# A change to a kernel

A Trainium2 kernel in raw Bass. Each change is traced through the code before it is run; then its result is given, and at the end why.

## The inputs

From the reference program:

~~~python
kernel_name = 'mk_decoder_postln_d1_seqx_r8_ba56e5'
~~~

The reference program's inputs, by name, type and shape:

~~~text
x: float32 [16, 128, 128]
ctx_1024: float32 [16, 128, 128]
L0_attn_W_in: float32 [512, 128]
L0_attn_b_in: float32 [512]
L0_attn_conv_w: float32 [256, 1, 3]
L0_attn_conv_b: float32 [256]
L0_attn_W_x: float32 [96, 256]
L0_attn_W_dt: float32 [256, 64]
L0_attn_b_dt: float32 [256]
L0_attn_A_log: float32 [256, 16]
L0_attn_W_out: float32 [128, 256]
L0_attn_b_out: float32 [128]
L0_xattn_Wq: float32 [128, 128]
L0_xattn_Wk: float32 [128, 128]
L0_xattn_Wv: float32 [128, 128]
L0_xattn_Wo: float32 [128, 128]
L0_ffn_w1: float32 [128, 512]
L0_ffn_b1: float32 [512]
L0_ffn_w2: float32 [512, 128]
L0_ffn_b2: float32 [128]
~~~

## The kernel

This version passes the check below. Parts that the changes do not touch are left out, as marked.

~~~python
from contextlib import ExitStack
import concourse.bass as bass
from concourse import mybir
ALU = mybir.AluOpType
ACT = mybir.ActivationFunctionType
AX = mybir.AxisListType
F32 = mybir.dt.float32
BF16 = mybir.dt.bfloat16
# ... lines 9 to 20 stand in the diff
    "probT_psum": 8, "probT_sb": 8, "pv_psum": 8, "rsum_ready": 1, "ctx_ready": 1,
    "ctxv_psum": 1, "ctxv_sb": 1, "oproj_psum": 1,
    "sum2_ready": 1, "stats2": 2, "carried2": 1, "moments2": 2, "lnvar2": 1, "rguess2": 1, "newton2": 2, "rstd2": 1, "x2_ready": 2,
    "x2T_psum": 1, "x2T_sb": 1, "h_psum": 2, "h_scaled": 4, "h_round": 1, "h_knot": 1, "h_negfrac": 1,
    "gelu_lo": 1, "gelu_hi": 1, "slope_ready": 1, "interp_ready": 1, "gelu_sum": 1, "hq_ready": 1,
    "ffn_psum": 2, "ffn_biased": 1, "ffn_round": 1,
# ... lines 27 to 33 stand in the diff
    DI = NBLK * P
    NST = A_log.shape[2]
    RANK = WdtT.shape[0]
    CHUNK = 32
    PB = 2
    T = PB * L
    NP = NB // PB
    NG = NST // 4
    UNITS = NG * PB
# ... lines 43 to 48 stand in the diff
    RND = 1.5 * 2.0 ** 23
    KNOT = 64.0
    RND_KNOT = RND * KNOT
    assert L == P and D == P and DI == 256 and NP % 2 == 0
    with ExitStack() as ctx:
        def sb(name, shape, dt=F32):
            return ctx.enter_context(nc.sbuf_tensor(name, shape, dt))
        def bank(name):
            return ctx.enter_context(nc.psum_tensor(name, [P, 512], F32))
        S = {n: ctx.enter_context(nc.semaphore(n)) for n in PER_PAIR}
        weights_loaded = ctx.enter_context(nc.semaphore("weights_loaded"))
        consts_ready = ctx.enter_context(nc.semaphore("consts_ready"))
        zeros_ready = ctx.enter_context(nc.semaphore("zeros_ready"))
        aexp_ready = ctx.enter_context(nc.semaphore("aexp_ready"))
        def due(name, i, count):
            return i * PER_PAIR[name] + count
        def known(i):
# ... lines 66 to 75 stand in the diff
        Aexp_sb = sb("Aexp_sb", [P, NBLK, NST])
        A_sb = sb("A_sb", [P, NBLK, NST])
        Wout_sb = sb("Wout_sb", [P, NBLK, D])
        bout_sb = sb("bout_sb", [P, D])
        Wq_sb = sb("Wq_sb", [P, D])
        Wk_sb = sb("Wk_sb", [P, D])
# ... lines 82 to 86 left out
        w2_sb = sb("w2_sb", [P, NF, D])
        b2_sb = sb("b2_sb", [P, D])
        b2s_sb = sb("b2s_sb", [P, D])
        ident = sb("ident", [P, P])
        ident_h = sb("ident_h", [P, P], BF16)
# ... lines 92 to 97 stand in the diff
        eps_b = sb("eps_b", [P, 1])
        ones_b = sb("ones_b", [P, 1])
        xT_sb = sb("xT_sb", [P, T])
        xtok = sb("xtok", [P, PB, D])
        xbias = sb("xbias", [P, PB, D])
        ctxT_sb = sb("ctxT_sb", [P, T])
        xcs = sb("xcs", [P, NBLK, PB, L + 2])
        cva = sb("cva", [P, NBLK, PB, L])
# ... lines 106 to 115 stand in the diff
        wz = sb("wz", [P, NBLK * T])
        lw = sb("lw", [P, NBLK * T])
        cz = sb("cz", [P, NBLK * T])
        mz = sb("mz", [P, NBLK * T])
        delta = [sb(f"delta{k}", [P, NBLK, T]) for k in range(2)]
        du = sb("du", [P, NBLK, T])
        duT = [sb(f"duT{k}", [P, PB, DI]) for k in range(2)]
# ... lines 123 to 132 stand in the diff
        moments = {k: sb(f"moments_{k}", [P, PB, 2]) for k in (1, 2, 3)}
        lnvar = {k: sb(f"lnvar_{k}", [P, PB]) for k in (1, 2, 3)}
        rguess = {k: sb(f"rguess_{k}", [P, PB]) for k in (1, 2, 3)}
        newt = {k: sb(f"newt_{k}", [P, 2, PB]) for k in (1, 2, 3)}
        rstd = {k: sb(f"rstd_{k}", [P, PB]) for k in (1, 2, 3)}
        x1T_sb = sb("x1T_sb", [P, T])
        kT_sb = sb("kT_sb", [P, T])
        q_sb = sb("q_sb", [P, T])
        kbd = sb("kbd", [P, PB, H, L])
# ... lines 142 to 156 left out
        gs = sb("gs", [P, NF * T])
        hq = sb("hq", [P, NF, T])
# ... lines 159 to 179 stand in the diff
        ATT = [38 + j + j // 3 for j in range(8)]
        def plan(*steps):
            slots = {}
# ... lines 183 to 197 stand in the diff
                turn(2 * g + 3, 1)
                turn(2 * g + 4, 0)
            for i in (NP - 1, NP, NP + 1):
                turn(i, i % 2)
# ... lines 202 to 244 left out
        def _(pe):
            mm = pe.matmul
            pe.wait_ge(weights_loaded, ALL_WEIGHTS)
            pe.wait_ge(consts_ready, CONSTS)
            def input_terms(i, par, n, db):
                pe.wait_ge(S["duT_sb"], due("duT_sb", i, 1))
                pe.wait_ge(S["diag_ready"], due("diag_ready", i, n + 1))
                if n > 0:
                    pe.wait_ge(S["state_ready"], due("state_ready", i, 2 * (n - 1) + db + 1))
                elif not known(i) or i > 0:
# ... lines 255 to 294 stand in the diff
                    pe.wait_ge(S["u_ready"], due("u_ready", i, 1))
# ... lines 296 to 308 stand in the diff
                    pe.wait_ge(S["bc_sb"], due("bc_sb", i, 1))
                    for db in range(NBLK):
                        last = mm(PM[:, db * T:(db + 1) * T], Wdt_sb[:, db * P:(db + 1) * P], dlt_sb[:],
                                  start=True, stop=True)
                    last.then_inc(S["z_psum"], 1)
                if step == "duT":
                    pe.wait_ge(S["du_ready"], due("du_ready", i, 1))
                    if not known(i) or i >= 3:
# ... lines 317 to 319 left out
                    for b in range(PB):
                        for db in range(NBLK):
# ... lines 322 to 346 stand in the diff
                                  start=True, stop=True)
# ... lines 348 to 355 stand in the diff
                if step == "q":
                    pe.wait_ge(S["x1T_sb"], due("x1T_sb", i, 1))
                    mm(PX[:, 0:T], Wq_sb[:], x1T_sb[:], start=True, stop=True).then_inc(S["q_psum"], 1)
                if step == "scores":
                    j, (b, hg) = arg, divmod(arg, HG)
# ... lines 361 to 368 left out
                    for h in range(4):
                        last = mm(SC[j % 2][:, h * L:(h + 1) * L], ident_h[:], mask_h[:], start=False, stop=(h == 3))
                    last.then_inc(S["scores_psum"], 1)
                if step == "probT":
                    j = arg
                    pe.wait_ge(S["prob_ready"], due("prob_ready", i, 4 * j + 4))
                    for h in range(4):
                        last = pe.transpose(SC[j % 2][:, h * L:(h + 1) * L], prob[j % 2][:, h, :], ident[:])
                    last.then_inc(S["probT_psum"], 1)
                if step == "pv":
                    j, (b, hg) = arg, divmod(arg, HG)
                    pe.wait_ge(S["probT_sb"], due("probT_sb", i, j + 1))
                    for h in range(4):
                        c = (b * H + 4 * hg + h) * (HD + 1)
                        last = mm(PX[:, c:c + HD + 1], probT[j % 2][:, h, :], vaug[:, b, 4 * hg + h, :],
                                  start=True, stop=True)
                    last.then_inc(S["pv_psum"], 1)
# ... lines 386 to 392 stand in the diff
                        last = pe.transpose(PM[:, b * L:(b + 1) * L], ctxv[:, b].rearrange("p h e -> p (h e)"), ident[:])
                    last.then_inc(S["ctxv_psum"], 1)
                if step == "oproj":
                    pe.wait_ge(S["ctxv_sb"], due("ctxv_sb", i, 1))
                    for b in range(PB):
                        last = mm(PM[:, b * D:(b + 1) * D], ctxvT[:, b * L:(b + 1) * L], Wo_sb[:], start=True, stop=True)
                    last.then_inc(S["oproj_psum"], 1)
                if step == "x2T":
# ... lines 401 to 403 left out
                    for b in range(PB):
                        last = pe.transpose(PM[:, b * L:(b + 1) * L], x2[:, b, :], ident[:])
                    last.then_inc(S["x2T_psum"], 1)
                if step == "hidden":
# ... lines 408 to 410 left out
                    for m in range(2):
                        f = 2 * k + m
                        last = mm(SC[k][:, m * T:(m + 1) * T], w1_sb[:, f * P:(f + 1) * P], x2T_sb[:],
                                  start=True, stop=True)
                    last.then_inc(S["h_psum"], 1)
                if step == "down":
# ... lines 417 to 436 stand in the diff
            EXP_LN = "natural_log_exp_and_others"
            act.preload_act_table_set(EXP_LN)
            act.wait_ge(weights_loaded, ALL_WEIGHTS)
            act.wait_ge(zeros_ready, ZEROS)
            fn(Aexp_sb[:], Alog_sb[:], ACT.Exp).then_inc(aexp_ready, 1)
            act.wait_ge(consts_ready, CONSTS)
# ... lines 443 to 447 left out
            def do(step, arg, i, par):
                if step == "decay":
                    ng, db, half = arg
# ... lines 451 to 453 left out
                    src = delta[par][:, db, :].rearrange("p (b c t) -> p b c t", b=PB, t=CHUNK)
                    for m in (2 * half, 2 * half + 1):
                        dst = decay[:, db, ng, :, m, :].rearrange("p b (c t) -> p b c t", t=CHUNK)
                        fn(dst[:, :, :, 1:], src[:, :, :, 1:], ACT.Exp,
                           scale=A_sb[:, db, 4 * ng + m:4 * ng + m + 1]).then_inc(S["decay_ready"], 1)
                if step == "xc_sb":
                    act.wait_ge(S["xc_psum"], due("xc_psum", i, 1))
                    if not known(i) or i > 0:
                        act.wait_ge(S["conv_done"], due("conv_done", i - 1, 2))
                    for db in range(NBLK):
# ... lines 464 to 479 stand in the diff
                if step == "softplus":
                    act.wait_ge(S["z_psum"], due("z_psum", i, 1))
                    if not known(i) or i > 0:
                        act.wait_ge(S["delta_ready"], due("delta_ready", i - 1, 1))
                    for db in range(NBLK):
                        fn(az[:, db, :], PM[:, db * T:(db + 1) * T], ACT.Abs, bias=bdt_sb[:, db:db + 1])\
# ... lines 486 to 490 left out
                    fn(ez[:], az[:].rearrange("p a t -> p (a t)"), ACT.Exp, scale=-1.0).then_inc(S["e_ready"], 1)
                if step == "ln":
                    act.wait_ge(S["w_ready"], due("w_ready", i, 1))
                    fn(lw[:], wz[:], ACT.Ln).then_inc(S["lnw_ready"], 1)
# ... lines 495 to 503 stand in the diff
                    act.wait_ge(S["kv_psum"], due("kv_psum", i, 1))
                    fn(kT_sb[:], PX[:, 0:T], ACT.Copy).then_inc(S["kT_sb"], 1)
                    fn(vaug[:, :, :, 0:HD], PX[:, T:2 * T].rearrange("p (b h e) -> p b h e", b=PB, h=H),
                       ACT.Copy).then_inc(S["v_sb"], 1)
                if step == "x1T":
                    act.wait_ge(S["x1T_psum"], due("x1T_psum", i, 1))
                    fn(x1T_sb[:], PX[:, 0:T], ACT.Copy).then_inc(S["x1T_sb"], 1)
# ... lines 511 to 531 left out
                if step == "hidden":
                    k = arg
                    act.wait_ge(S["h_psum"], due("h_psum", i, k + 1))
                    for m in range(2):
                        f = 2 * k + m
                        fn(hs[:, f * T:(f + 1) * T], SC[k][:, m * T:(m + 1) * T], ACT.Identity,
                           bias=b1s_sb[:, f:f + 1], scale=FIX).then_inc(S["h_scaled"], 1)
                if step == "gelu":
                    act.wait_ge(S["h_knot"], due("h_knot", i, 1))
                    fn(ga[:], hk[:], ACT.Gelu, bias=g_lo[:, 0:1], scale=1.0 / FIX).then_inc(S["gelu_lo"], 1)
                    fn(gb[:], hk[:], ACT.Gelu, bias=g_hi[:, 0:1], scale=1.0 / FIX).then_inc(S["gelu_hi"], 1)
                    act.preload_act_table_set(EXP_LN)
            run(act, plan(
# ... lines 545 to 562 stand in the diff
            gp.wait_ge(weights_loaded, ALL_WEIGHTS)
            gp.wait_ge(zeros_ready, ZEROS)
            def do(step, arg, i, par):
                if step == "softplus":
                    ones = ones_b[:].to_broadcast([P, NBLK * T])
                    gp.wait_ge(S["e_ready"], due("e_ready", i, 1))
                    gp.tensor_tensor(wz[:], ez[:], ones, ALU.add).then_inc(S["w_ready"], 1)
                    gp.wait_ge(S["w_ready"], due("w_ready", i, 1))
                    gp.tensor_tensor(mz[:], wz[:], ones, ALU.subtract).then_inc(S["corr_ready"], 1)
                    gp.wait_ge(S["corr_ready"], due("corr_ready", i, 1))
                    gp.tensor_tensor(cz[:], mz[:], ez[:], ALU.subtract).then_inc(S["log1p_ready"], 1)
                    gp.wait_ge(S["log1p_ready"], due("log1p_ready", i, 1))
                    gp.wait_ge(S["z_used"], due("z_used", i, 4))
                    gp.tensor_tensor(mz[:], rz[:].rearrange("p a t -> p (a t)"), cz[:], ALU.subtract)\
                        .then_inc(S["delta_part"], 1)
                if step == "delta":
                    gp.wait_ge(S["delta_part"], due("delta_part", i, 1))
                    gp.wait_ge(S["lnw_ready"], due("lnw_ready", i, 1))
                    gp.tensor_tensor(delta[par][:].rearrange("p a t -> p (a t)"), mz[:], lw[:], ALU.add)\
                        .then_inc(S["delta_ready"], 1)
                    gp.wait_ge(S["delta_ready"], due("delta_ready", i, 1))
                    gp.wait_ge(S["u_ready"], due("u_ready", i, 1))
# ... lines 585 to 590 stand in the diff
                    if n >= 2:
                        gp.wait_ge(S["dbu_psum"], due("dbu_psum", i, 2 * (n - 2) + 2))
                    elif not known(i) or i > 0:
                        gp.wait_ge(S["dbu_psum"], due("dbu_psum", i - 1, 2 * (n + 6) + 2))
                    gp.tensor_tensor(diag[n % 2][:], ident[:].unsqueeze(1).to_broadcast([P, 4, L]),
                                     bc[par][:, b, 4 * ng:4 * ng + 4].unsqueeze(2).to_broadcast([P, 4, L]),
                                     ALU.mult).then_inc(S["diag_ready"], 1)
                if step == "xbias":
                    gp.wait_ge(S["xtok_loaded"], due("xtok_loaded", i, 16))
                    if not known(i) or i > 0:
                        gp.wait_ge(S["sum1_ready"], due("sum1_ready", i - 1, 1))
                    gp.tensor_tensor(xbias[:], xtok[:], bout_sb[:].unsqueeze(1).to_broadcast([P, PB, D]),
                                     ALU.add).then_inc(S["xbias_ready"], 1)
                if step == "kbd":
                    b, hg = divmod(arg, HG)
                    gp.wait_ge(S["kT_sb"], due("kT_sb", i, 1))
                    gp.tensor_tensor(kbd[:, b, 4 * hg:4 * hg + 4, :],
                                     kT_sb[:, b * L:(b + 1) * L].unsqueeze(1).to_broadcast([P, 4, L]),
# ... lines 609 to 617 stand in the diff
            ve.wait_ge(weights_loaded, ALL_WEIGHTS)
            ts(b1s_sb[:], b1_sb[:], FIX, None, ALU.mult).then_inc(consts_ready, 1)
# ... lines 620 to 625 stand in the diff
            ve.wait_ge(consts_ready, CONSTS)
            def moments_of(k, i, src):
                for b in range(PB):
                    ve.bn_stats(stats[k][:, b, :], src[:, b, :]).then_inc(S[f"stats{k}"], 1)
# ... lines 630 to 633 left out
            def normalise(k, i, src, dst):
# ... lines 635 to 641 left out
                stt(rstd[k][:], newt[k][:, 1, :], 1.5, rguess[k][:], ALU.add, ALU.mult).then_inc(S[f"rstd{k}"], 1)
                ve.wait_ge(S[f"rstd{k}"], due(f"rstd{k}", i, 1))
                for b in range(PB):
                    ts(dst[:, b, :], src[:, b, :], moments[k][:, b, 0:1], rstd[k][:, b:b + 1], ALU.subtract,
                       ALU.mult).then_inc(S[f"x{k}_ready"], 1)
            def scan(i, n, db):
# ... lines 648 to 678 stand in the diff
                        ts(cva[:, db], xcs[:, db, :, 2:L + 2], cw_sb[:, db, 2:3], cb_sb[:, db:db + 1], ALU.mult,
                           ALU.add).then_inc(S["conv_a"], 1)
                    for db in range(NBLK):
                        ve.wait_ge(S["conv_a"], due("conv_a", i, db + 1))
                        stt(cvb[:, db], xcs[:, db, :, 1:L + 1], cw_sb[:, db, 1:2], cva[:, db], ALU.mult,
                            ALU.add).then_inc(S["conv_b"], 1)
                    for db in range(NBLK):
# ... lines 686 to 707 stand in the diff
                    tt(sum1[:].rearrange("p b c -> p (b c)"), PX[:, 0:PB * D], xbias[:].rearrange("p b c -> p (b c)"),
                       ALU.add).then_inc(S["sum1_ready"], 1)
                    ve.wait_ge(S["sum1_ready"], due("sum1_ready", i, 1))
                    moments_of(1, i, sum1)
                if step == "x1":
# ... lines 713 to 756 left out
                if step == "sum3":
# ... lines 758 to 763 left out
                    stt(sum3[:], fr[:], 1.0 / FIX, x2[:], ALU.mult, ALU.add).then_inc(S["sum3_ready"], 1)
                    ve.wait_ge(S["sum3_ready"], due("sum3_ready", i, 1))
                    moments_of(3, i, sum3)
                if step == "x3":
                    if not known(i) or i > 0:
# ... lines 769 to 780 stand in the diff
    from concourse import mybir as _mybir
    from concourse.bass_utils import run_bass_kernel_spmd
    g = {k: np.asarray(v) for k, v in inputs.items()}
    P = 128
    def cols(v):
        return v.reshape((v.shape[0] // P, P) + v.shape[1:]).swapaxes(0, 1)
    x, c = g["x"], g["ctx_1024"]
    NB, L, D = x.shape
    H, HD = 16, 8
    arrays = {
        "x": x,
        "xT": x.transpose(2, 0, 1).reshape(D, NB // 2, 2 * L),
# ... lines 793 to 799 stand in the diff
        "WdtT": g["L0_attn_W_dt"].T,
        "b_dt": cols(g["L0_attn_b_dt"]),
        "A_log": cols(g["L0_attn_A_log"]),
        "WoutT": cols(g["L0_attn_W_out"].T),
        "b_out": g["L0_attn_b_out"],
# ... lines 805 to 807 left out
        "WoT": g["L0_xattn_Wo"].T,
        "w1": g["L0_ffn_w1"],
        "b1": cols(g["L0_ffn_b1"]),
        "w2": cols(g["L0_ffn_w2"]),
        "b2": g["L0_ffn_b2"],
# ... lines 813 to 818 stand in the diff
    for name, a in arrays.items():
        a = np.ascontiguousarray(a)
        feed[f"in_{name}"] = a
        args.append(nc.dram_tensor(f"in_{name}", a.shape, _mybir.dt.from_np(a.dtype), kind="ExternalInput").ap())
    out = nc.dram_tensor("out_x", x.shape, _mybir.dt.float32, kind="ExternalOutput").ap()
# ... lines 824 to 826 left out
~~~

## The check

Each version is built for the chip and then run in the instruction-level simulator with its race detector on. The run must end, and the outputs must be finite and agree with the reference within bounds. A version can fail by a data race, a semaphore race, a deadlock, NaN or inf, wrong values, a read of memory that it has not written, or a refusal by the build. The simulator fills memory that was never written with NaN and refuses most reads of bytes that still belong to an earlier tile.

## Change 1, to the kernel above

~~~diff
--- before.py
+++ after.py
@@ -9,12 +9,13 @@
 PER_PAIR = {
     "xT_loaded": 16, "xtok_loaded": 16, "ctxT_loaded": 16, "out_stored": 16,
     "xc_psum": 1, "xc_sb": 2, "conv_a": 2, "conv_b": 2, "conv_done": 2, "u_ready": 1,
-    "res_psum": 1, "res_biased": 1, "gate_ready": 1,
+    "res_psum": 1, "gate_ready": 2,
     "xp_psum": 1, "dlt_sb": 1, "bc_sb": 1, "z_psum": 1, "z_used": 4, "e_ready": 1, "w_ready": 1,
     "lnw_ready": 1, "corr_ready": 1, "log1p_ready": 1, "delta_part": 1, "delta_ready": 1, "du_ready": 1,
-    "duT_psum": 1, "duT_sb": 1,
-    "decay_ready": 32, "diag_ready": 8, "dbu_psum": 16, "state_ready": 16, "stateT_psum": 16, "y_acc": 32,
-    "y_summed": 1, "y_gated": 1, "yT_psum": 1, "yT_sb": 1, "xbias_ready": 1, "proj_psum": 1,
+    "duT_psum": 1, "duT_sb": 1, "c_psum": 1, "c_sb": 1, "c_high": 1, "c_rest": 1, "c_mid": 1, "c_split": 2,
+    "decay_ready": 32, "diag_ready": 8, "dbu_psum": 16, "state_ready": 16,
+    "cbc_psum": 8, "prod_ready": 16, "y_acc": 8,
+    "y_gated": 1, "xbias_ready": 1, "proj_psum": 1,
     "sum1_ready": 1, "stats1": 2, "carried1": 1, "moments1": 2, "lnvar1": 1, "rguess1": 1, "newton1": 2, "rstd1": 1, "x1_ready": 2,
     "x1T_psum": 1, "x1T_sb": 1, "kv_psum": 1, "kT_sb": 1, "v_sb": 1, "q_psum": 1, "q_sb": 1,
     "kbd_ready": 8, "scores_psum": 8, "max_ready": 8, "nmax_ready": 8, "prob_ready": 32,
@@ -27,7 +28,8 @@
     "sum3_ready": 1, "stats3": 2, "carried3": 1, "moments3": 2, "lnvar3": 1, "rguess3": 1, "newton3": 2, "rstd3": 1, "x3_ready": 2,
 }
 def decoder_kernel(nc, x, xT, ctxT, WinT, bin_conv, bin_gate, conv_w, conv_b, WxT, WdtT, b_dt, A_log, WoutT,
-                   b_out, WqT, WkT, WvT, WoT, w1, b1, w2, b2, ident_in, mask_in, headmask_in, out):
+                   b_out, WqT, WkT, WvT, WoT, w1, b1, w2, b2, ident_in, mask_in, headmask_in, staterows_in,
+                   out):
     NB, L, D = x.shape
     P = 128
     NBLK = 2
@@ -43,6 +45,7 @@
     H, HD = 16, 8
     HG = H // 4
     NF = w1.shape[1] // P
+    C3 = 3 * 2 * NST
     SCALE = float(HD) ** -0.5
     EPS = 1e-5
     FIX = 256.0
@@ -66,10 +69,11 @@
             return isinstance(i, int)
         Win_sb = sb("Win_sb", [P, 2 * DI])
         bconv_in = sb("bconv_in", [P, NBLK])
-        bgate_in = sb("bgate_in", [P, DI])
+        bgate_in = sb("bgate_in", [P, NBLK])
         cw_sb = sb("cw_sb", [P, NBLK, 3])
         cb_sb = sb("cb_sb", [P, NBLK])
         Wx_sb = sb("Wx_sb", [P, NBLK, RANK + 2 * NST])
+        Wx3_sb = sb("Wx3_sb", [P, NBLK, 3, 2 * NST])
         Wdt_sb = sb("Wdt_sb", [RANK, DI])
         bdt_sb = sb("bdt_sb", [P, NBLK])
         Alog_sb = sb("Alog_sb", [P, NBLK, NST])
@@ -92,6 +96,9 @@
         mask_f = sb("mask_f", [P, P])
         mask_h = sb("mask_h", [P, P], BF16)
         hmask = sb("hmask", [P, H])
+        srow = sb("srow", [C3, NST])
+        sel_h = sb("sel_h", [C3, NST, P], BF16)
+        zero_h = sb("zero_h", [C3, P], BF16)
         g_lo = sb("g_lo", [P, 1])
         g_hi = sb("g_hi", [P, 1])
         wait_carrier = sb("wait_carrier", [P, 1])
@@ -106,10 +113,9 @@
         cvb = sb("cvb", [P, NBLK, PB, L])
         cvc = sb("cvc", [P, NBLK, PB, L])
         u_sb = sb("u_sb", [P, NBLK, T])
-        resb = sb("resb", [P, PB * DI])
-        gate = [sb(f"gate{k}", [P, PB, DI]) for k in range(2)]
+        gate = [sb(f"gate{k}", [P, NBLK, T]) for k in range(2)]
         dlt_sb = sb("dlt_sb", [RANK, T])
-        bc = [sb(f"bc{k}", [P, PB, 2 * NST]) for k in range(2)]
+        bc = [sb(f"bc{k}", [P, PB, NST]) for k in range(2)]
         az = sb("az", [P, NBLK, T])
         rz = sb("rz", [P, NBLK, T])
         ez = sb("ez", [P, NBLK * T])
@@ -123,10 +129,12 @@
         decay = sb("decay", [P, NBLK, NG, PB, 4, L])
         diag = [sb(f"diag{k}", [P, 4, L]) for k in range(2)]
         state = [sb(f"state{k}", [P, NBLK, 4, L]) for k in range(2)]
-        yacc = sb("yacc", [P, PB, 2, DI])
-        ysum = sb("ysum", [P, PB, DI])
-        yg = sb("yg", [P, PB, DI])
-        yT_sb = sb("yT_sb", [P, NBLK, T])
+        csplit = [sb(f"csplit{k}", [C3, T], BF16) for k in range(2)]
+        c_all = sb("c_all", [C3, T])
+        crest = sb("crest", [C3, T])
+        cmid = sb("cmid", [C3, T], BF16)
+        prod = [sb(f"prod{k}", [P, NBLK, 4, L]) for k in range(2)]
+        yg = sb("yg", [P, NBLK, T])
         sum1, sum2, sum3 = (sb(f"sum{k}", [P, PB, D]) for k in (1, 2, 3))
         x1, x2, x3 = (sb(f"x{k}", [P, PB, D]) for k in (1, 2, 3))
         stats = {k: sb(f"stats_{k}", [P, PB, 6]) for k in (1, 2, 3)}
@@ -159,21 +167,23 @@
         fo = sb("fo", [P, PB, D])
         fr = sb("fr", [P, PB, D])
         DB = [bank("DB0"), bank("DB1")]
-        HT = [bank("HT0"), bank("HT1")]
+        CB = bank("CB")
+        YA = bank("YA")
         SC = [bank("SC0"), bank("SC1")]
         PX = bank("PX")
         PM = bank("PM")
         loads = [
-            (Win_sb[:], WinT), (bconv_in[:], bin_conv), (bgate_in[:], bin_gate.partition_broadcast(P)),
+            (Win_sb[:], WinT), (bconv_in[:], bin_conv), (bgate_in[:], bin_gate),
             (cw_sb[:], conv_w), (cb_sb[:], conv_b), (Wx_sb[:], WxT), (Wdt_sb[:], WdtT), (bdt_sb[:], b_dt),
             (Alog_sb[:], A_log), (Wout_sb[:], WoutT), (bout_sb[:], b_out.partition_broadcast(P)),
             (Wq_sb[:], WqT), (Wk_sb[:], WkT), (Wv_sb[:], WvT), (Wo_sb[:], WoT),
             (w1_sb[:], w1), (b1_sb[:], b1), (w2_sb[:], w2), (b2_sb[:], b2.partition_broadcast(P)),
             (ident[:], ident_in), (mask_f[:], mask_in), (hmask[:], headmask_in),
+            (srow[:], staterows_in),
         ]
         ALL_WEIGHTS = 16 * len(loads)
-        CONSTS = 5
-        ZEROS = 7
+        CONSTS = 7
+        ZEROS = 8
         x_pairs = x.rearrange("(g b) t c -> g t b c", b=PB)
         out_pairs = out.rearrange("(g b) t c -> g t b c", b=PB)
         SLOTS = 3 * UNITS
@@ -183,15 +193,12 @@
             for place, name, arg in steps:
                 slots.setdefault(place % SLOTS, []).append((place // SLOTS, name, arg))
             return slots
-        def run(eng, steps, unit, do):
+        def run(eng, steps, do):
             def turn(i, par):
-                for n in range(UNITS):
-                    for part in range(3):
-                        if not known(i) or 0 <= i < NP:
-                            unit(i, par, n, part)
-                        for lag, name, arg in steps.get(3 * n + part, []):
-                            if not known(i) or 0 <= i - lag < NP:
-                                do(name, arg, i - lag, (par + lag) % 2)
+                for slot in range(SLOTS):
+                    for lag, name, arg in steps.get(slot, []):
+                        if not known(i) or 0 <= i - lag < NP:
+                            do(name, arg, i - lag, (par + lag) % 2)
             for i in (-1, 0, 1, 2):
                 turn(i, i % 2)
             with eng.Fori(0, (NP - 4) // 2) as g:
@@ -255,40 +262,55 @@
                     pe.wait_ge(S["state_ready"], due("state_ready", i - 1, 14 + db + 1))
                 mm(DB[db][:], duT[par][:, n % PB, db * P:(db + 1) * P], diag[n % 2][:].rearrange("p a t -> p (a t)"),
                    start=True, stop=True).then_inc(S["dbu_psum"], 1)
-            def transpose_states(i, n):
-                pe.wait_ge(S["state_ready"], due("state_ready", i, 2 * n + 2))
-                for k in range(2):
-                    if n > 0:
-                        pe.wait_ge(S["y_acc"], due("y_acc", i, 4 * (n - 1) + 2 * k + 2))
-                    elif not known(i) or i > 0:
-                        pe.wait_ge(S["y_acc"], due("y_acc", i - 1, 28 + 2 * k + 2))
-                    for m in range(2):
-                        for db in range(NBLK):
-                            last = pe.transpose(HT[k][:, (2 * m + db) * P:(2 * m + db + 1) * P],
-                                                state[n % 2][:, db, 2 * k + m, :], ident[:])
-                    last.then_inc(S["stateT_psum"], 1)
-            def unit(i, par, n, part):
-                if part < 2 and n + 1 < UNITS:
-                    input_terms(i, par, n + 1, part)
-                elif part == 2:
-                    transpose_states(i, n)
             def do(step, arg, i, par):
                 if step == "terms":
-                    input_terms(i, par, 0, arg)
+                    n, db = arg
+                    input_terms(i, par, n, db)
+                if step == "c":
+                    pe.wait_ge(S["u_ready"], due("u_ready", i, 1))
+                    pe.wait_ge(S["duT_sb"], due("duT_sb", i, 1))
+                    for db in range(NBLK):
+                        last = mm(PM[0:C3, 0:T], Wx3_sb[:, db].rearrange("p r n -> p (r n)"), u_sb[:, db, :],
+                                  start=(db == 0), stop=(db == 1))
+                    last.then_inc(S["c_psum"], 1)
+                if step == "cbc":
+                    n, (ng, b) = arg, divmod(arg, PB)
+                    pe.wait_ge(S["c_split"], due("c_split", i, 2))
+                    if n > 0:
+                        pe.wait_ge(S["prod_ready"], due("prod_ready", i, 2 * n))
+                    elif not known(i) or i > 0:
+                        pe.wait_ge(S["prod_ready"], due("prod_ready", i - 1, 2 * UNITS))
+                    for m in range(4):
+                        last = mm(CB[:, m * L:(m + 1) * L], sel_h[:, 4 * ng + m, :], csplit[par][:, b * L:(b + 1) * L],
+                                  start=True, stop=True)
+                    last.then_inc(S["cbc_psum"], 1)
+                if step == "acc":
+                    n, b = arg, arg % PB
+                    if n == 0:
+                        if not known(i) or i > 0:
+                            pe.wait_ge(S["y_gated"], due("y_gated", i - 1, 1))
+                        mm(YA[:], zero_h[:], sel_h[:, 0:4, :].rearrange("p a t -> p (a t)"), start=True, stop=False)
+                    pe.wait_ge(S["prod_ready"], due("prod_ready", i, 2 * n + 2))
+                    for db in range(NBLK):
+                        for m in range(4):
+                            c = db * T + b * L
+                            last = mm(YA[:, c:c + L], ident[:], prod[n % 2][:, db, m, :], start=False,
+                                      stop=(n == UNITS - 1 and db == 1 and m == 3))
+                    last.then_inc(S["y_acc"], 1)
                 if step == "xc":
                     pe.wait_ge(S["xT_loaded"], due("xT_loaded", i, 16))
                     if not known(i) or i >= 4:
                         pe.wait_ge(S["ffn_biased"], due("ffn_biased", i - 4, 1))
                     elif i >= 1:
-                        pe.wait_ge(S["duT_sb"], due("duT_sb", i - 1, 1))
+                        pe.wait_ge(S["c_sb"], due("c_sb", i - 1, 1))
                     for db in range(NBLK):
                         last = mm(PM[:, db * T:(db + 1) * T], Win_sb[:, db * P:(db + 1) * P], xT_sb[:],
                                   start=True, stop=True)
                     last.then_inc(S["xc_psum"], 1)
                 if step == "res":
                     pe.wait_ge(S["xc_sb"], due("xc_sb", i, 2))
-                    for b in range(PB):
-                        last = mm(PM[:, b * DI:(b + 1) * DI], xT_sb[:, b * L:(b + 1) * L], Win_sb[:, DI:2 * DI],
+                    for db in range(NBLK):
+                        last = mm(PM[:, db * T:(db + 1) * T], Win_sb[:, DI + db * P:DI + (db + 1) * P], xT_sb[:],
                                   start=True, stop=True)
                     last.then_inc(S["res_psum"], 1)
                 if step == "xp":
@@ -296,13 +318,13 @@
                     if not known(i) or i >= 3:
                         pe.wait_ge(S["sum2_ready"], due("sum2_ready", i - 3, 1))
                     else:
-                        pe.wait_ge(S["res_biased"], due("res_biased", i, 1))
+                        pe.wait_ge(S["gate_ready"], due("gate_ready", i, 2))
                     for db in range(NBLK):
                         mm(PM[0:RANK, 0:T], Wx_sb[:, db, 0:RANK], u_sb[:, db, :], start=(db == 0), stop=(db == 1))
                     for b in range(PB):
                         for db in range(NBLK):
-                            last = mm(PM[:, T + b * 32:T + (b + 1) * 32], u_sb[:, db, b * L:(b + 1) * L],
-                                      Wx_sb[:, db, RANK:RANK + 2 * NST], start=(db == 0), stop=(db == 1))
+                            last = mm(PM[:, T + b * NST:T + (b + 1) * NST], u_sb[:, db, b * L:(b + 1) * L],
+                                      Wx_sb[:, db, RANK:RANK + NST], start=(db == 0), stop=(db == 1))
                     last.then_inc(S["xp_psum"], 1)
                 if step == "z":
                     pe.wait_ge(S["dlt_sb"], due("dlt_sb", i, 1))
@@ -322,25 +344,19 @@
                             last = pe.transpose(PM[:, (2 * b + db) * P:(2 * b + db + 1) * P],
                                                 du[:, db, b * L:(b + 1) * L], ident[:])
                     last.then_inc(S["duT_psum"], 1)
-                if step == "yT":
+                if step == "proj":
                     pe.wait_ge(S["y_gated"], due("y_gated", i, 1))
-                    if not known(i) or i > 0:
-                        pe.wait_ge(S["ctx_ready"], due("ctx_ready", i - 1, 1))
-                    for db in range(NBLK):
-                        for b in range(PB):
-                            last = pe.transpose(PX[:, (2 * db + b) * P:(2 * db + b + 1) * P],
-                                                yg[:, b, db * P:(db + 1) * P], ident[:])
-                    last.then_inc(S["yT_psum"], 1)
-                if step == "proj":
-                    pe.wait_ge(S["yT_sb"], due("yT_sb", i, 1))
+                    pe.wait_ge(S["kT_sb"], due("kT_sb", i, 1))
+                    pe.wait_ge(S["v_sb"], due("v_sb", i, 1))
                     for b in range(PB):
                         for db in range(NBLK):
-                            last = mm(PX[:, b * D:(b + 1) * D], yT_sb[:, db, b * L:(b + 1) * L], Wout_sb[:, db, :],
+                            last = mm(PX[:, b * D:(b + 1) * D], yg[:, db, b * L:(b + 1) * L], Wout_sb[:, db, :],
                                       start=(db == 0), stop=(db == 1))
                     last.then_inc(S["proj_psum"], 1)
                 if step == "kv":
                     pe.wait_ge(S["ctxT_loaded"], due("ctxT_loaded", i, 16))
-                    pe.wait_ge(S["sum1_ready"], due("sum1_ready", i, 1))
+                    if not known(i) or i > 0:
+                        pe.wait_ge(S["ctx_ready"], due("ctx_ready", i - 1, 1))
                     mm(PX[:, 0:T], Wk_sb[:], ctxT_sb[:], start=True, stop=True)
                     for b in range(PB):
                         last = mm(PX[:, T + b * D:T + (b + 1) * D], ctxT_sb[:, b * L:(b + 1) * L], Wv_sb[:],
@@ -348,8 +364,7 @@
                     last.then_inc(S["kv_psum"], 1)
                 if step == "x1T":
                     pe.wait_ge(S["x1_ready"], due("x1_ready", i, 2))
-                    pe.wait_ge(S["kT_sb"], due("kT_sb", i, 1))
-                    pe.wait_ge(S["v_sb"], due("v_sb", i, 1))
+                    pe.wait_ge(S["sum1_ready"], due("sum1_ready", i, 1))
                     for b in range(PB):
                         last = pe.transpose(PX[:, b * L:(b + 1) * L], x1[:, b, :], ident[:])
                     last.then_inc(S["x1T_psum"], 1)
@@ -386,7 +401,7 @@
                 if step == "ctxvT":
                     pe.wait_ge(S["ctx_ready"], due("ctx_ready", i, 1))
                     if not known(i) or i + 3 < NP:
-                        pe.wait_ge(S["res_biased"], due("res_biased", i + 3, 1))
+                        pe.wait_ge(S["gate_ready"], due("gate_ready", i + 3, 2))
                     else:
                         pe.wait_ge(S["ffn_biased"], due("ffn_biased", i - 1, 1))
                     for b in range(PB):
@@ -417,20 +432,21 @@
                     b = arg
                     pe.wait_ge(S["hq_ready"], due("hq_ready", i, 1))
                     if not known(i) or i + 3 < NP:
-                        pe.wait_ge(S["duT_sb"], due("duT_sb", i + 3, 1))
+                        pe.wait_ge(S["c_sb"], due("c_sb", i + 3, 1))
                     for f in range(NF):
                         last = mm(PM[:, b * D:(b + 1) * D], hq[:, f, b * L:(b + 1) * L], w2_sb[:, f, :],
                                   start=(f == 0), stop=(f == NF - 1))
                     last.then_inc(S["ffn_psum"], 1)
             run(pe, plan(
-                (-24, "xc", 0), (-22, "res", 0), (-17, "xp", 0), (-15, "z", 0), (-8, "duT", 0),
-                (-3, "terms", 0), (-2, "terms", 1),
-                (28, "yT", 0), (30, "proj", 0), (32, "kv", 0), (34, "x1T", 0), (36, "q", 0),
+                (-24, "xc", 0), (-22, "res", 0), (-17, "xp", 0), (-15, "z", 0), (-8, "duT", 0), (-6, "c", 0),
+                *[(3 * n + db - 3, "terms", (n, db)) for n in range(UNITS) for db in range(NBLK)],
+                *[(3 * n - 1, "cbc", n) for n in range(UNITS)], *[(3 * n + 4, "acc", n) for n in range(UNITS)],
+                (28, "kv", 0), (31, "proj", 0), (35, "x1T", 0), (36, "q", 0),
                 *[(ATT[j] + 2, "probT", j) for j in range(8)],
                 *[(ATT[j] + 3, "pv", j) for j in range(8)],
                 *[(ATT[j], "scores", j) for j in range(8)],
                 (52, "ctxvT", 0), (54, "oproj", 0), (58, "x2T", 0), (60, "hidden", 0), (61, "hidden", 1),
-                (66, "down", 0), (67, "down", 1)), unit, do)
+                (66, "down", 0), (67, "down", 1)), do)
         @block.scalar
         def _(act):
             fn = act.activation
@@ -464,16 +480,24 @@
                         fn(xcs[:, db, :, 2:], PM[:, db * T:(db + 1) * T].rearrange("p (b t) -> p b t", b=PB),
                            ACT.Identity, bias=bconv_in[:, db:db + 1]).then_inc(S["xc_sb"], 1)
                 if step == "silu":
+                    act.wait_ge(S["res_psum"], due("res_psum", i, 1))
+                    if not known(i) or i >= 2:
+                        act.wait_ge(S["y_gated"], due("y_gated", i - 2, 1))
+                    for db in range(NBLK):
+                        fn(gate[par][:, db, :], PM[:, db * T:(db + 1) * T], ACT.Silu,
+                           bias=bgate_in[:, db:db + 1]).then_inc(S["gate_ready"], 1)
                     act.wait_ge(S["conv_done"], due("conv_done", i, 2))
                     if not known(i) or i > 0:
                         act.wait_ge(S["du_ready"], due("du_ready", i - 1, 1))
+                        act.wait_ge(S["c_psum"], due("c_psum", i - 1, 1))
                     fn(u_sb[:].rearrange("p a t -> p (a t)"), cvc[:].rearrange("p a b t -> p (a b t)"),
                        ACT.Silu).then_inc(S["u_ready"], 1)
-                    act.wait_ge(S["res_biased"], due("res_biased", i, 1))
-                    if not known(i) or i >= 2:
-                        act.wait_ge(S["y_gated"], due("y_gated", i - 2, 1))
-                    fn(gate[par][:].rearrange("p b c -> p (b c)"), resb[:], ACT.Silu).then_inc(S["gate_ready"], 1)
                     act.preload_act_table_set(EXP_LN)
+                if step == "c":
+                    act.wait_ge(S["c_psum"], due("c_psum", i, 1))
+                    if not known(i) or i > 0:
+                        act.wait_ge(S["c_rest"], due("c_rest", i - 1, 1))
+                    fn(c_all[:], PM[0:C3, 0:T], ACT.Copy).then_inc(S["c_sb"], 1)
                 if step == "dlt":
                     act.wait_ge(S["xp_psum"], due("xp_psum", i, 1))
                     fn(dlt_sb[:], PM[0:RANK, 0:T], ACT.Copy).then_inc(S["dlt_sb"], 1)
@@ -495,9 +519,6 @@
                 if step == "duT":
                     act.wait_ge(S["duT_psum"], due("duT_psum", i, 1))
                     fn(duT[par][:].rearrange("p b c -> p (b c)"), PM[:], ACT.Copy).then_inc(S["duT_sb"], 1)
-                if step == "yT":
-                    act.wait_ge(S["yT_psum"], due("yT_psum", i, 1))
-                    fn(yT_sb[:].rearrange("p a t -> p (a t)"), PX[:], ACT.Copy).then_inc(S["yT_sb"], 1)
                 if step == "rstd":
                     rstd_guess(arg, i)
                 if step == "kv":
@@ -545,18 +566,19 @@
                 *[(6 * (ng - 1) + 3 * db + half, "decay", (ng, db, half))
                   for ng in range(NG) for db in range(NBLK) for half in range(2)],
                 (-23, "xc_sb", 0), (-20, "silu", 0), (-16, "dlt", 0), (-14, "softplus", 0), (-12, "ln", 0),
-                (-7, "duT", 0),
-                (29, "yT", 0), (32, "rstd", 1), (33, "kv", 0), (35, "x1T", 0), (37, "q", 0),
+                (-7, "duT", 0), (-5, "c", 0),
+                (29, "kv", 0), (33, "rstd", 1), (35, "x1T", 0), (37, "q", 0),
                 *[(ATT[j] + 1, "prob", j) for j in range(8)],
                 *[(ATT[j] + 2, "probT", j) for j in range(8)],
                 (53, "ctxvT", 0), (56, "rstd", 2), (59, "x2T", 0), (61, "hidden", 0), (62, "hidden", 1),
-                (63, "gelu", 0), (69, "rstd", 3)), lambda *a: None, do)
+                (63, "gelu", 0), (69, "rstd", 3)), do)
         @block.gpsimd
         def _(gp):
             gp.memset(xcs[:], 0.0).then_inc(zeros_ready, 1)
             gp.memset(decay[:], 0.0).then_inc(zeros_ready, 1)
             gp.memset(vaug[:], 1.0).then_inc(zeros_ready, 1)
             gp.memset(eps_b[:], EPS).then_inc(zeros_ready, 1)
+            gp.memset(zero_h[:], 0.0).then_inc(zeros_ready, 1)
             gp.memset(ones_b[:], 1.0).then_inc(zeros_ready, 1)
             gp.memset(g_lo[:], -RND_KNOT / FIX).then_inc(zeros_ready, 1)
             gp.memset(g_hi[:], (KNOT - RND_KNOT) / FIX).then_inc(zeros_ready, 1)
@@ -585,6 +607,18 @@
                     if not known(i) or i > 0:
                         gp.wait_ge(S["duT_psum"], due("duT_psum", i - 1, 1))
                     gp.tensor_tensor(du[:], delta[par][:], u_sb[:], ALU.mult).then_inc(S["du_ready"], 1)
+                if step == "csplit":
+                    one = ones_b[0:C3].to_broadcast([C3, T])
+                    gp.wait_ge(S["c_sb"], due("c_sb", i, 1))
+                    if not known(i) or i >= 2:
+                        gp.wait_ge(S["cbc_psum"], due("cbc_psum", i - 2, UNITS))
+                    if not known(i) or i > 0:
+                        gp.wait_ge(S["c_split"], due("c_split", i - 1, 2))
+                    gp.tensor_tensor(csplit[par][:], c_all[:], one, ALU.mult).then_inc(S["c_high"], 1)
+                    gp.wait_ge(S["c_high"], due("c_high", i, 1))
+                    gp.tensor_tensor(crest[:], c_all[:], csplit[par][:], ALU.subtract).then_inc(S["c_rest"], 1)
+                    gp.wait_ge(S["c_rest"], due("c_rest", i, 1))
+                    gp.tensor_tensor(cmid[:], crest[:], one, ALU.mult).then_inc(S["c_mid"], 1)
                 if step == "diag":
                     n, (ng, b) = arg, divmod(arg, PB)
                     gp.wait_ge(S["bc_sb"], due("bc_sb", i, 1))
@@ -609,9 +643,9 @@
                                      hmask[:, 4 * hg:4 * hg + 4].unsqueeze(2).to_broadcast([P, 4, L]),
                                      ALU.mult).then_inc(S["kbd_ready"], 1)
             run(gp, plan(
-                (-13, "softplus", 0), (-11, "delta", 0),
+                (-13, "softplus", 0), (-11, "delta", 0), (-4, "csplit", 0),
                 *[(3 * n - 5, "diag", n) for n in range(UNITS)],
-                (24, "xbias", 0), *[(34 + j, "kbd", j) for j in range(8)]), lambda *a: None, do)
+                (24, "xbias", 0), *[(30 + j, "kbd", j) for j in range(8)]), do)
         @block.vector
         def _(ve):
             tt, ts, stt = ve.tensor_tensor, ve.tensor_scalar, ve.scalar_tensor_tensor
@@ -620,6 +654,10 @@
             ts(b2s_sb[:], b2_sb[:], FIX, None, ALU.mult).then_inc(consts_ready, 1)
             ve.tensor_copy(ident_h[:], ident[:]).then_inc(consts_ready, 1)
             ve.tensor_copy(mask_h[:], mask_f[:]).then_inc(consts_ready, 1)
+            ve.tensor_copy(Wx3_sb[:],
+                           Wx_sb[:, :, RANK:RANK + 2 * NST].unsqueeze(2).to_broadcast([P, NBLK, 3, 2 * NST]))\
+                .then_inc(consts_ready, 1)
+            ve.tensor_copy(sel_h[:], srow[:].unsqueeze(2).to_broadcast([C3, NST, P])).then_inc(consts_ready, 1)
             ve.wait_ge(aexp_ready, 1)
             ts(A_sb[:], Aexp_sb[:], -1.0, None, ALU.mult).then_inc(consts_ready, 1)
             ve.wait_ge(zeros_ready, ZEROS)
@@ -648,31 +686,34 @@
                 ng, b = divmod(n, PB)
                 ve.wait_ge(S["decay_ready"], due("decay_ready", i, 8 * ng + 4 * db + 4))
                 if n >= 2:
-                    ve.wait_ge(S["stateT_psum"], due("stateT_psum", i, 2 * (n - 2) + 2))
+                    ve.wait_ge(S["prod_ready"], due("prod_ready", i, 2 * (n - 2) + db + 1))
                 elif not known(i) or i > 0:
-                    ve.wait_ge(S["stateT_psum"], due("stateT_psum", i - 1, 2 * (n + 6) + 2))
+                    ve.wait_ge(S["prod_ready"], due("prod_ready", i - 1, 2 * (n + 6) + db + 1))
                 ve.wait_ge(S["dbu_psum"], due("dbu_psum", i, 2 * n + db + 1))
                 ve.tensor_tensor_scan(state[n % 2][:, db].rearrange("p a t -> p (a t)"),
                                       decay[:, db, ng, b].rearrange("p a t -> p (a t)"), DB[db][:], 0.0,
                                       ALU.mult, ALU.add).then_inc(S["state_ready"], 1)
-            def accumulate(i, par, n):
-                ng, b = divmod(n, PB)
-                for m in range(4):
-                    ve.wait_ge(S["stateT_psum"], due("stateT_psum", i, 2 * n + m // 2 + 1))
-                    src = HT[m // 2][:, (m % 2) * DI:(m % 2 + 1) * DI]
-                    c = bc[par][:, b, NST + 4 * ng + m:NST + 4 * ng + m + 1]
-                    dst = yacc[:, b, m % 2, :]
-                    if ng == 0 and m < 2:
-                        ts(dst, src, c, None, ALU.mult).then_inc(S["y_acc"], 1)
-                    else:
-                        ve.wait_ge(S["y_acc"], due("y_acc", i, 4 * n + m - 1 if m >= 2 else 4 * (n - 2) + m + 3))
-                        stt(dst, src, c, dst, ALU.mult, ALU.add).then_inc(S["y_acc"], 1)
-            def unit(i, par, n, part):
-                if part < 2:
-                    scan(i, n, part)
-                elif n >= 1:
-                    accumulate(i, par, n - 1)
+            def times_c(i, n, db):
+                ve.wait_ge(S["state_ready"], due("state_ready", i, 2 * n + db + 1))
+                ve.wait_ge(S["cbc_psum"], due("cbc_psum", i, n + 1))
+                if n >= 2:
+                    ve.wait_ge(S["y_acc"], due("y_acc", i, n - 1))
+                elif not known(i) or i > 0:
+                    ve.wait_ge(S["y_acc"], due("y_acc", i - 1, n + 7))
+                tt(prod[n % 2][:, db].rearrange("p a t -> p (a t)"), state[n % 2][:, db].rearrange("p a t -> p (a t)"),
+                   CB[:], ALU.mult).then_inc(S["prod_ready"], 1)
             def do(step, arg, i, par):
+                if step == "csplit":
+                    mid, low = slice(2 * NST, 4 * NST), slice(4 * NST, 6 * NST)
+                    ve.wait_ge(S["c_mid"], due("c_mid", i, 1))
+                    ve.tensor_copy(csplit[par][mid], cmid[mid]).then_inc(S["c_split"], 1)
+                    tt(csplit[par][low], crest[low], cmid[low], ALU.subtract).then_inc(S["c_split"], 1)
+                if step == "scan":
+                    n, db = arg
+                    scan(i, n, db)
+                if step == "times_c":
+                    n, db = arg
+                    times_c(i, n, db)
                 if step == "conv":
                     for db in range(NBLK):
                         ve.wait_ge(S["xc_sb"], due("xc_sb", i, db + 1))
@@ -686,22 +727,16 @@
                         ve.wait_ge(S["conv_b"], due("conv_b", i, db + 1))
                         stt(cvc[:, db], xcs[:, db, :, 0:L], cw_sb[:, db, 0:1], cvb[:, db], ALU.mult,
                             ALU.add).then_inc(S["conv_done"], 1)
-                if step == "res":
-                    ve.wait_ge(S["res_psum"], due("res_psum", i, 1))
-                    tt(resb[:].rearrange("p (b c) -> p b c", b=PB), PM[:].rearrange("p (b c) -> p b c", b=PB),
-                       bgate_in[:].unsqueeze(1).to_broadcast([P, PB, DI]), ALU.add).then_inc(S["res_biased"], 1)
                 if step == "bc":
                     ve.wait_ge(S["dlt_sb"], due("dlt_sb", i, 1))
                     ve.wait_ge(S["xp_psum"], due("xp_psum", i, 1))
-                    ve.tensor_copy(bc[par][:].rearrange("p b n -> p (b n)"), PM[:, T:T + PB * 2 * NST])\
+                    ve.tensor_copy(bc[par][:].rearrange("p b n -> p (b n)"), PM[:, T:T + PB * NST])\
                         .then_inc(S["bc_sb"], 1)
                 if step == "gate":
-                    accumulate(i, par, UNITS - 1)
-                    ve.wait_ge(S["y_acc"], due("y_acc", i, 32))
-                    tt(ysum[:], yacc[:, :, 0, :], yacc[:, :, 1, :], ALU.add).then_inc(S["y_summed"], 1)
-                    ve.wait_ge(S["y_summed"], due("y_summed", i, 1))
-                    ve.wait_ge(S["gate_ready"], due("gate_ready", i, 1))
-                    tt(yg[:], ysum[:], gate[par][:], ALU.mult).then_inc(S["y_gated"], 1)
+                    ve.wait_ge(S["y_acc"], due("y_acc", i, UNITS))
+                    ve.wait_ge(S["gate_ready"], due("gate_ready", i, 2))
+                    tt(yg[:].rearrange("p a t -> p (a t)"), YA[:], gate[par][:].rearrange("p a t -> p (a t)"),
+                       ALU.mult).then_inc(S["y_gated"], 1)
                 if step == "sum1":
                     ve.wait_ge(S["proj_psum"], due("proj_psum", i, 1))
                     ve.wait_ge(S["xbias_ready"], due("xbias_ready", i, 1))
@@ -769,12 +804,14 @@
                         ve.wait_ge(S["out_stored"], due("out_stored", i - 1, 16))
                     normalise(3, i, sum3, x3)
             run(ve, plan(
-                (-22, "conv", 0), (-21, "res", 0), (-16, "bc", 0),
-                (26, "gate", 0), (31, "sum1", 0), (33, "x1", 0),
+                *[(3 * n + db, "scan", (n, db)) for n in range(UNITS) for db in range(NBLK)],
+                *[(3 * n + 2 + db, "times_c", (n, db)) for n in range(UNITS) for db in range(NBLK)],
+                (-22, "conv", 0), (-16, "bc", 0), (-3, "csplit", 0),
+                (27, "gate", 0), (32, "sum1", 0), (34, "x1", 0),
                 *[(ATT[j] + 1, "max", j) for j in range(8)],
                 (51, "ctxv", 0), (55, "sum2", 0), (57, "x2", 0),
                 (62, "knots", 0), (63, "frac", 0), (64, "slope", 0), (65, "interp", 0), (65, "hq", 0),
-                (68, "sum3", 0), (70, "x3", 0)), unit, do)
+                (68, "sum3", 0), (70, "x3", 0)), do)
 def kernel(**inputs):
     import numpy as np
     import concourse.bacc as bacc
@@ -793,7 +830,7 @@
         "ctxT": c.transpose(2, 0, 1).reshape(D, NB // 2, 2 * L),
         "WinT": g["L0_attn_W_in"].T,
         "bin_conv": cols(g["L0_attn_b_in"][:256]),
-        "bin_gate": g["L0_attn_b_in"][256:],
+        "bin_gate": cols(g["L0_attn_b_in"][256:]),
         "conv_w": cols(g["L0_attn_conv_w"][:, 0, :]),
         "conv_b": cols(g["L0_attn_conv_b"]),
         "WxT": cols(g["L0_attn_W_x"].T),
@@ -813,6 +850,7 @@
         "ident": np.eye(P, dtype=np.float32),
         "mask": np.where(np.tril(np.ones((L, L), bool)), 0.0, -1e30).astype(np.float32),
         "headmask": np.repeat(np.eye(H, dtype=np.float32), HD, axis=0),
+        "staterows": np.tile(np.concatenate([np.zeros((16, 16)), np.eye(16)]), (3, 1)).astype(np.float32),
     }
     nc = bacc.Bacc("TRN2", target_bir_lowering=False, num_devices=1)
     feed, args = {}, []
~~~

### Trace

1. Hunks in order.
 - PER_PAIR: `gate_ready` 2, `y_acc` 8, `prod_ready` 16, `cbc_psum` 8, the `c_*` names new; `res_biased`, `stateT_psum`, `y_summed`, `yT_*` gone.
 - Signature: `staterows_in`. `C3` = 96 for NST = 16.
 - SBUF: `bgate_in` reshaped; `Wx3_sb`, `srow`, `sel_h`, `zero_h`, `csplit`, `c_all`, `crest`, `cmid`, `prod` new; `gate`, `bc`, `yg` reshaped; `resb`, `yacc`, `ysum`, `yT_sb` gone.
 - PSUM: `HT` pair becomes `CB`, `YA`. Loads, CONSTS 7, ZEROS 8. `run` loses `unit`.
 - PE: `c`, `cbc`, `acc` added; transposes and `yT` dropped; `kv` moved before `proj`.
 - ACT: gate Silu straight from PM; `c` copy. GpSimd: `zero_h`, `csplit`, earlier `kbd`. Vector: two constants, `times_c`, `csplit`, new `gate`. Host: `cols` for the gate bias, `staterows`.

2. Counts. CONSTS: b1s, b2s, ident_h, mask_h, Wx3, sel_h, A_sb make 7. ZEROS: xcs, decay, vaug, eps, zero_h, ones, g_lo, g_hi make 8. Does PE see `zero_h` written? PE waits only on weights and consts, but `A_sb` waits `aexp_ready`, and Aexp follows `act.wait_ge(zeros_ready, ZEROS)`. Closed. `srow` is in `loads`, and ALL_WEIGHTS uses `len(loads)`. `staterows` comes last in the dictionary, as in the signature before `out`.

3. Space. PSUM: DB 2, CB, YA, SC 2, PX, PM fill 8 banks. SBUF: about 17 KB is added (prod 8192, sel_h 4096) and about 11.5 KB removed; growth is near 5.5 KB, and the printed large tensors (decay 32 KB, kbd 16 KB) are well below the limit; the full total cannot be formed.

4. Values. `staterows` row r is one-hot at column r%32-16 when r%32 is at least 16, so `sel_h[:, s, :]` picks rows 16+s, 48+s, 80+s: C's high, mid and low parts. `csplit` first holds high in all 96 rows; `crest` = c - high; `cmid` = bf16(crest); Vector then puts mid in rows 32-63 and crest - cmid in 64-95. Their sum recovers fp32 C nearly exactly. Start partitions 32 and 64 are each alike between inputs. CB column m*L+t holds C(4ng+m, t) on every partition, matching state's [4, L]. YA column `db*T + b*L` matches `gate` and `yg` [P, NBLK, T], and `proj` takes `yg[:, db, b*L...]` as lhsT with channels on partitions. Correct.

5. Accumulation in YA. The `zero_h` matmul has start=True over all 512 columns, sets every bit, and writes 0; the later 64 matmuls use start=False. The Trainium skill's PSUM page says one start clears the whole bank's bits and later writes without it add where bits are set. No second start falls in YA during the pair. Each CB matmul is a single group, so clearing bits loses no data there. `times_c` and `gate` each have one PSUM input, so the page's limit of one for VectorE holds.

6. Can csplit scratch be overwritten early? ACT `c_all` waits `c_rest` (i-1). GpSimd waits `c_split` (i-1, 2) before crest and cmid, and `cbc_psum` (i-2, 8) before csplit[par]. Between its own operations it waits `c_high` and `c_rest`. Vector waits `c_mid`; PE waits `c_split` 2, which implies the high rows. Ordered.

7. prod, state, CB. n=0: cbc waits `prod_ready` (i-1, 16); times_c waits `y_acc` (i-1, 7), acc(6), the last reader of prod[0]. n=4: cbc waits 8; times_c waits y_acc 3, acc(2). n=7: y_acc 6, acc(5). Scan n waits prod 2(n-2)+db+1, so state[n%2] was consumed. CB is rewritten only after both db products. Closed.

8. YA, yg, gate. acc(0) waits `y_gated` (i-1). Does the new gate overwrite yg before proj reads it? Gate i has no such wait, but Vector earlier in program order ran sum1 (i-1) after waiting `proj_psum`. Gate[par] is rewritten after `y_gated` (i-2).

9. PM chain. res → gate Silu (2) → ctxvT of i-3, or xp when i<3. For i of 3 and up xp waits sum2_ready (i-3), which lies behind ctxvT and hence gate_ready (i, 2). c waits `duT_sb`; down of i-3 waits `c_sb` (i); xc waits ffn_biased (i-4), or c_sb for i of 1 to 3. No gap. u_sb is also protected by `c_psum` (i-1).

10. PX chain. kv waits ctx_ready (i-1); proj waits kT_sb and v_sb; sum1 reads; x1T waits sum1_ready and x1_ready; q waits x1T_sb. kT of the previous pair was read by GpSimd's kbd, which scores awaited through kbd_ready, and vaug by pv, all before ctx_ready. kbd rewritten after kT_sb is behind those too.

11. Deadlock. SLOTS = 24. PE at slot 3n-1 holds on cbc(n) until times_c(n-1, 1), Vector slot 3n. Does Vector need anything later from PE first? Vector slots 17, 20, 23 run max for scores issued at PE slots 16, 19, 22; slot 8 needs xp and proj at PE slot 7; sum3 at 20 needs down at 18 and 19. At slot 3n scans and times_c precede the rest, and scan(n, 0) needs terms(n, 0), PE slot 3n-3. For n=0, PE slot 23 awaits Vector slot 0 of the next turn: scan(0, 0) there needs terms issued at PE slot 21, then times_c(7, 1); max 7 stands after it. No cycle.

12. Other crossings: PE slot 18 down awaits ACT c at slot 19, fed by PE c earlier in slot 18; ACT prob at 17 needs earlier scores. GpSimd csplit at 20, Vector csplit at 21, cbc at 23. PE slot 4: acc(0) needs Vector slot 3 gate, which needs acc(7) at PE slot 1; ctxvT needs ACT silu at slot 4, whose y_gated comes from Vector slot 3. Consistent. Turn -1 and turns NP, NP+1 drop steps; symbolic i+3 reaches at most NP-1.

13. Left-out lines (the DMA block, decay waits) are unprinted; nothing printed conflicts with them. The riskiest new access is CB's rewrite under the Vector product, closed by `prod_ready` 2*n. The forecast is a pass, with residual doubt in the long cross-engine schedule.

Verdict before the run: it passes the check (chance of passing: 86 in 100).

### Result

The version passed the check.

## Why change 1 passed

A near version failed with a data race:

~~~text
RaceCondition: Serialization hazard (Pool instruction with Q7 core 0 reading SBUF partitions 64-79 then Pool instruction with Q7 core 4 reading SBUF partitions 64-79): the earlier instruction is Pool instruction #25 and engine Pool is only synchronized with Pool instructions through #24 when the current instruction issues; two Q7 cores both reading, or both writing, the same 16 SBUF partitions at the same time can corrupt data and hang the Pool engine (seen on trn2 hardware). Make the Pool engine wait for the earlier instruction's completion before it issues the current one.
Earlier instruction:
[cut]
~~~

From that version to this one (the hunks that bear on the fault; 3 others are left out):

~~~diff
--- before.py
+++ after.py
@@ -609,18 +609,15 @@
                     gp.tensor_tensor(du[:], delta[par][:], u_sb[:], ALU.mult).then_inc(S["du_ready"], 1)
                 if step == "csplit":
-                    mid, low = slice(2 * NST, 4 * NST), slice(4 * NST, 6 * NST)
+                    one = ones_b[0:C3].to_broadcast([C3, T])
                     gp.wait_ge(S["c_sb"], due("c_sb", i, 1))
                     if not known(i) or i >= 2:
                         gp.wait_ge(S["cbc_psum"], due("cbc_psum", i - 2, UNITS))
-                    gp.tensor_copy(csplit[par][:], c_all[:]).then_inc(S["c_high"], 1)
+                    if not known(i) or i > 0:
+                        gp.wait_ge(S["c_split"], due("c_split", i - 1, 2))
+                    gp.tensor_tensor(csplit[par][:], c_all[:], one, ALU.mult).then_inc(S["c_high"], 1)
                     gp.wait_ge(S["c_high"], due("c_high", i, 1))
-                    gp.tensor_tensor(crest[low], c_all[low], csplit[par][low], ALU.subtract).then_inc(S["c_rest"], 1)
-                    gp.tensor_tensor(csplit[par][mid], c_all[mid], csplit[par][mid], ALU.subtract)\
-                        .then_inc(S["c_rest"], 1)
-                    gp.wait_ge(S["c_rest"], due("c_rest", i, 2))
-                    gp.tensor_copy(cmid[low], crest[low]).then_inc(S["c_mid"], 1)
-                    gp.wait_ge(S["c_mid"], due("c_mid", i, 1))
-                    gp.tensor_tensor(csplit[par][low], crest[low], cmid[low], ALU.subtract)\
-                        .then_inc(S["c_split"], 1)
+                    gp.tensor_tensor(crest[:], c_all[:], csplit[par][:], ALU.subtract).then_inc(S["c_rest"], 1)
+                    gp.wait_ge(S["c_rest"], due("c_rest", i, 1))
+                    gp.tensor_tensor(cmid[:], crest[:], one, ALU.mult).then_inc(S["c_mid"], 1)
                 if step == "diag":
                     n, (ng, b) = arg, divmod(arg, PB)
@@ -707,4 +704,9 @@
                    CB[:], ALU.mult).then_inc(S["prod_ready"], 1)
             def do(step, arg, i, par):
+                if step == "csplit":
+                    mid, low = slice(2 * NST, 4 * NST), slice(4 * NST, 6 * NST)
+                    ve.wait_ge(S["c_mid"], due("c_mid", i, 1))
+                    ve.tensor_copy(csplit[par][mid], cmid[mid]).then_inc(S["c_split"], 1)
+                    tt(csplit[par][low], crest[low], cmid[low], ALU.subtract).then_inc(S["c_split"], 1)
                 if step == "scan":
                     n, db = arg
@@ -805,5 +807,5 @@
                 *[(3 * n + db, "scan", (n, db)) for n in range(UNITS) for db in range(NBLK)],
                 *[(3 * n + 2 + db, "times_c", (n, db)) for n in range(UNITS) for db in range(NBLK)],
-                (-22, "conv", 0), (-16, "bc", 0),
+                (-22, "conv", 0), (-16, "bc", 0), (-3, "csplit", 0),
                 (27, "gate", 0), (32, "sum1", 0), (34, "x1", 0),
                 *[(ATT[j] + 1, "max", j) for j in range(8)],
~~~

The place most likely to break is the three-way split of C, because its mid and low parts start at partitions 32 and 64. The deciding rule comes from the message: two Q7 cores must not both read, or both write, the same 16 partitions unless Pool waits for the earlier instruction. Cores count from the operand's start, so a Pool operand sliced `[low]` gives partitions 64-79 to core 0, while one starting at 0 gives them to core 4.

The near version ran `gp.tensor_tensor(csplit[par][low], crest[low], cmid[low], ALU.subtract)` and incremented `c_split`, which no later Pool line awaited. Its earlier `[low]` operations were followed by waits on `c_rest` and `c_mid`. The named pair is therefore likely that subtract and the next full-width Pool operation, likely a `diag` multiply.

Here Pool works only from partition 0: `gp.tensor_tensor(crest[:], c_all[:], csplit[par][:], ALU.subtract)` and `gp.tensor_tensor(cmid[:], crest[:], one, ALU.mult)`. Core 4 then reads 64-79 in these operations as in the 128-partition ones. The sliced work moved to Vector: `tt(csplit[par][low], crest[low], cmid[low], ALU.subtract)`, ordered behind `c_mid`. No chip run is shown.

The trace in hindsight. The forecast was right. The recount agrees: 16960 bytes added against 11512 removed, 64 adding matmuls into YA, 7 constants, 8 memsets that raise `zeros_ready`, and the slots of steps 11 and 12. Steps 5 to 12 carried the verdict; step 6 showed the split's buffers ordered. What is missing is the Pool core map: step 4 checks start partitions 32 and 64 only for Vector's inputs, and no step asks which Q7 core reads 64-79 in neighbouring Pool instructions. Step 13 therefore names CB's rewrite as the riskiest access, and its closing line is sound. The pass settles the doubt over the cross-engine schedule in the simulator. Step 3 left the full space total unformed, and step 13 set the left-out lines aside.

To carry over. When a change gives GpSimd operands that start at partition 32 or 64 beside operands that start at 0, work out which Q7 core touches each 16-partition group in each instruction, and require a Pool wait where the core changes.
